# A change to a kernel

A Trainium2 kernel in raw Bass. Each change is traced through the code before it is run; then its result is given, and at the end why.

## The inputs

From the reference program:

~~~python
kernel_name = 'mk_conv_seq_d2_conv_nhwc384_r4_8acd6d'
~~~

The reference program's inputs, by name, type and shape:

~~~text
x: float32 [16, 16, 16, 96]
L0_conv_n1_g: float32 [96]
L0_conv_n1_b: float32 [96]
L0_conv_w_in: float32 [96, 192]
L0_conv_b_in: float32 [192]
L0_conv_k_conv: float32 [3, 3, 1, 192]
L0_conv_on_g: float32 [192]
L0_conv_on_b: float32 [192]
L0_conv_w_out: float32 [192, 96]
L0_conv_b_out: float32 [96]
L0_conv_n2_g: float32 [96]
L0_conv_n2_b: float32 [96]
L0_conv_w1: float32 [96, 384]
L0_conv_b1: float32 [384]
L0_conv_w2: float32 [384, 96]
L0_conv_b2: float32 [96]
L1_conv_norm1_scale: float32 [96]
L1_conv_norm1_bias: float32 [96]
L1_conv_Wu: float32 [96, 96]
L1_conv_bu: float32 [96]
L1_conv_Wg: float32 [96, 96]
L1_conv_bg: float32 [96]
L1_conv_A: float32 [96, 96]
L1_conv_norm2_scale: float32 [96]
L1_conv_norm2_bias: float32 [96]
L1_conv_mlp_w1: float32 [96, 384]
L1_conv_mlp_b1: float32 [384]
L1_conv_mlp_w2: float32 [384, 96]
L1_conv_mlp_b2: float32 [96]
~~~

## The kernel

This version passes the check below. Parts that the changes do not touch are left out, as marked.

~~~python
from contextlib import ExitStack
import concourse.bass as bass
from concourse import mybir
F32 = mybir.dt.float32
F32R = mybir.dt.float32r
ALU = mybir.AluOpType
ACT = mybir.ActivationFunctionType
IMAGES, SIDE, D = 16, 16, 96
INNER, HIDDEN, STEPS = 2 * D, 4 * D, 8
DECAY, GAIN = 0.6, 0.4
P = 128
TOKENS = SIDE * SIDE
TILES = IMAGES // 2
TILE = 2 * TOKENS
CHUNKS = TILE // P
HB = INNER - P
HJ = HIDDEN // P
ROW = SIDE + 1
IMG = ROW * ROW
LEAD = ROW + 1
TAPS = [(dy, dx) for dy in (-1, 0, 1) for dx in (-1, 0, 1)]
EPS0, EPS1 = 1e-5, 1e-6
COLS = (["n1_g", "n1_b", "b_inA", "b_inB"] + [f"kA{t}" for t in range(9)] + [f"kB{t}" for t in range(9)]
# ... lines 24 to 28 left out
def tile_known(t):
    return not isinstance(t, int) or 0 <= t < TILES
def is_last(t):
    return isinstance(t, int) and t == TILES - 1
def wait(engine, sem, count):
    if not isinstance(count, int) or count > 0:
        engine.wait_ge(sem, count)
def build(nc, x, cols_d, rows_d, w0_d, w1_d, mix_d, ident_d, out):
    x_d = x.rearrange("(t i p) f -> t p i f", i=2, p=P)
    out_d = out.rearrange("(t i p) f -> t p i f", i=2, p=P)
    with ExitStack() as ctx:
        def sb(name, cols, dt=F32, rows=P):
            return ctx.enter_context(nc.sbuf_tensor(name, [rows, cols], dt))
        def sem(name):
            return ctx.enter_context(nc.semaphore(name))
        bank = [ctx.enter_context(nc.psum_tensor(f"bank{b}", [P, 512], F32)) for b in range(8)]
# ... lines 45 to 47 left out
        w1 = sb("w1", 960)
        mix = sb("mix", 2 * TOKENS)
        ident = sb("ident", P)
        ones = sb("ones", P)
        onbA, onbB = sb("onbA", P), sb("onbB", P)
        wi_f, w1_f, m1_f, w3_f = sb("wi_f", 384), sb("w1_f", 384), sb("m1_f", 384), sb("w3_f", 288)
        wi_h, w1_h, m1_h, w3_h = (sb(n, c, F32R) for n, c in (("wi_h", 384), ("w1_h", 384), ("m1_h", 384), ("w3_h", 288)))
        wi_l, w1_l, m1_l, w3_l = (sb(n, c, F32R) for n, c in (("wi_l", 384), ("w1_l", 384), ("m1_l", 384), ("w3_l", 288)))
        woA_f, woB_f = sb("woA_f", D), sb("woB_f", D)
        woA, woB0, woB1 = sb("woA", D), sb("woB0", D), sb("woB1", D)
        a_i, a_half, wuT, wuai = sb("a_i", D), sb("a_half", D), sb("wuT", D), sb("wuai", D)
        bias = sb("bias", 16)
        brow = sb("brow", D)
        B = {n: bias[:, k:k + 1] for k, n in enumerate(
            ["inA", "inB", "b1_0", "b1_1", "b1_2", "m1_0", "m1_1", "m1_2", "u", "g", "u_neg_half", "g_half", "v_half"])}
        def col(name, n=P):
            k = COLS.index(name)
            return cols[0:n, k:k + 1]
        x_all = sb("x_all", TILES * CHUNKS * D)
        st1, mv1, rs1, ng1 = sb("st1", 24), sb("mv1", 8), sb("rs1", 4), sb("ng1", 4)
        st2, mv2, rs2, ng2 = sb("st2", 24), sb("mv2", 8), sb("rs2", 4), sb("ng2", 4)
        stm, mvm, rsm = sb("stm", 24), sb("mvm", 8), sb("rsm", 4)
        st3, mv3, rs3 = sb("st3", 24), sb("mv3", 8), sb("rs3", 4)
        st4, mv4, rs4, ng4 = sb("st4", 24), sb("mv4", 8), sb("rs4", 4), sb("ng4", 4)
        power, minus, eps0, eps1 = (sb(n, 4) for n in ("power", "minus", "eps0", "eps1"))
        xn1, xn2, xn3, xn4 = (sb(f"xn{k}", CHUNKS * D) for k in (1, 2, 3, 4))
        xc1, xc2, xc3, xc4 = (sb(f"xc{k}", TILE) for k in (1, 2, 3, 4))
        xh1, xh2, xh3, xh4 = (sb(f"xh{k}", TILE, F32R) for k in (1, 2, 3, 4))
        xl1, xl2, xl3, xl4 = (sb(f"xl{k}", TILE, F32R) for k in (1, 2, 3, 4))
        SPAN_A, SPAN_B = LEAD + 2 * IMG + LEAD, LEAD + IMG + LEAD
        pA, pB = sb("pA", SPAN_A), sb("pB", SPAN_B)
        cA, cB = sb("cA", (2 * SIDE + 1) * SIDE), sb("cB", TOKENS)
        local = sb("local", 2 * 2 * INNER)
        mixed = sb("mixed", 2 * 2 * INNER)
        mcA, mcB = sb("mcA", TILE), sb("mcB", TOKENS)
        xb, x2 = sb("xb", CHUNKS * D), sb("x2", CHUNKS * D)
        hid = sb("hid", HJ * TILE)
        th, nu, vh, q, h8 = (sb(n, TILE) for n in ("th", "nu", "vh", "q", "h8"))
        x4, x4b, y = sb("x4", CHUNKS * D), sb("x4b", CHUNKS * D), sb("y", CHUNKS * D)
        hid1 = sb("hid1", HJ * TILE)
        s = {n: sem(n) for n in (
            "cols_loaded", "ident_loaded", "rows_loaded", "w0_loaded", "w0_loaded2", "mix_loaded", "w1_loaded", "ones_set", "pads_zero", "prep", "prep_psum", "prep_high", "prep_low",
            "x_loaded", "bn1_step", "mv1_ready", "ln1_step", "xn1_ready", "trx_done", "x1_split", "x1_lo",
            "p_psum", "p_ready", "tap0_done", "conv_step", "cT_done", "local_ready", "mix_done", "mixed_ready",
            "bnm_step", "mvm_ready", "lnm_step", "mtr_done", "mc_ready", "wout_done", "xb_ready", "x2_ready",
            "bn2_step", "mv2_ready", "ln2_step", "xn2_ready", "x2b_ready", "tr2_done", "x2_split", "x2_lo",
            "hid_psum", "gelu_done", "w2_done", "x3_ready",
            "bn3_step", "mv3_ready", "ln3_step", "xn3_ready", "tr3_done", "x3_split", "x3_lo", "ugv_psum",
            "ugv_ready", "bits_set", "seeded", "step_done", "q_ready", "h8_ready", "trh_done", "x4_ready",
            "bn4_step", "mv4_ready", "ln4_step", "xn4_ready", "x4b_ready", "tr4_done", "x4_split", "x4_lo",
            "hid1_psum", "gelu1_done", "m2_done", "y_ready", "y_stored")}
        block = ctx.enter_context(nc.Block())
        def x_tile(t):
            return x_all[:, bass.ts(t, CHUNKS * D)]
        def half(h):
            return slice(h * TOKENS, (h + 1) * TOKENS)
        def rec(k, h):
            return bank[REC_BANK[2 * h + k % 2]][0:D, 0:TOKENS]
        def run(engine, body0, body1, turn, head=lambda i: None):
            for i in range(-2, 3):
                body0(i)
            with engine.Fori(3, TILES - 2) as i:
                body0(i)
            for i in range(TILES - 2, TILES + 1):
                body0(i)
                head(i)
            turn()
            body1(1)
            with engine.Fori(2, TILES - 2) as i:
                body1(i)
            for i in range(TILES - 2, TILES + 2):
                body1(i)
        def vgu_bank(t):
            return (2, 3, T_BANK) if isinstance(t, int) and t == 0 else M1_BANK
        def tap_views(k):
            dy, dx = TAPS[k]
            at = LEAD + dy * ROW + dx
            shifted = (pA[:, at:at + (2 * SIDE + 1) * ROW], pB[:, at:at + SIDE * ROW])
            return [(acc[:, :].rearrange("c (r w) -> c r w", w=SIDE),
                     src.rearrange("c (r w) -> c r w", w=ROW)[:, :, 0:SIDE])
                    for acc, src in zip((cA, cB), shifted)]
        @block.sync
        def _(sp):
# ... lines 131 to 133 left out
            def load_x(t):
                sp.wait_ge(s["x_loaded"], 16 * t)
                sp.dma_start(x_tile(t).rearrange("p (i f) -> p i f", i=2), x_d[t]).then_inc(s["x_loaded"], 16)
# ... lines 137 to 149 left out
        def _(pool):
# ... lines 151 to 156 left out
            def split_low(lo, v, hi):
                return pool.tensor_tensor(lo[0:D, :], v[0:D, :], hi[0:D, :].bitcast(F32), ALU.subtract)
            def inverse_std(rs, mv, eps, step, done):
                pool.tensor_tensor(rs[:, :], mv[:, 1:8:2], eps[:, :], ALU.add).then_inc(step, 1)
                pool.wait_ge(step, done + 1)
                pool.tensor_tensor(rs[:, :], rs[:, :], power[:, :], ALU.pow).then_inc(step, 1)
            def minus_mean(ng, mv, step):
                pool.tensor_tensor(ng[:, :], mv[:, 0:8:2], minus[:, :], ALU.mult).then_inc(step, 1)
            def normalize(xn, v, ng, rs, ready):
                for k in range(CHUNKS):
                    pool.tensor_scalar(xn[:, k * D:(k + 1) * D], v[:, k * D:(k + 1) * D], ng[:, k:k + 1],
                                       rs[:, k:k + 1], ALU.add, ALU.mult).then_inc(ready, 1)
            def add_row(res, v, row, ready):
                pool.tensor_tensor(res.rearrange("p (k c) -> p k c", c=D),
                                   v.rearrange("p (k c) -> p k c", c=D),
                                   row.unsqueeze(1).broadcast_to([P, CHUNKS, D]), ALU.add).then_inc(ready, 1)
            def setup2():
                for count, low, v, high in ((8, w3_l, w3_f, w3_h), (9, m1_l, m1_f, m1_h)):
                    pool.wait_ge(s["prep_high"], count)
                    pool.tensor_tensor(low[0:D, :], v[0:D, :], high[0:D, :].bitcast(F32), ALU.subtract)\
                        .then_inc(s["prep_low"], 1)
            def body0(i):
                n, f, c, m, g = i + 2, i + 1, i, i - 1, i - 2
                if tile_known(f):
                    pool.wait_ge(s["x1_split"], 2 * f + 2)
                    wait(pool, s["p_psum"], 2 * f)
                    split_low(xl1, xc1, xh1).then_inc(s["x1_lo"], 1)
                if tile_known(g):
                    add_row(x_tile(g), x2[:, :], rows[:, D:2 * D], s["x2b_ready"])
                if tile_known(n):
                    pool.wait_ge(s["mv1_ready"], 4 * n + 4)
                    wait(pool, s["xn1_ready"], 4 * n)
                    minus_mean(ng1, mv1, s["ln1_step"])
                    inverse_std(rs1, mv1, eps0, s["ln1_step"], 4 * n + 1)
                    pool.wait_ge(s["ln1_step"], 4 * n + 3)
                    pool.tensor_tensor(ng1[:, :], ng1[:, :], rs1[:, :], ALU.mult).then_inc(s["ln1_step"], 1)
                if tile_known(g):
                    pool.wait_ge(s["x2_split"], 2 * g + 2)
                    wait(pool, s["hid_psum"], 3 * g)
                    split_low(xl2, xc2, xh2).then_inc(s["x2_lo"], 1)
                if tile_known(m):
                    pool.wait_ge(s["mvm_ready"], 4 * m + 4)
                    inverse_std(rsm, mvm, eps0, s["lnm_step"], 2 * m)
                    if isinstance(i, int) and i == 1:
                        setup2()
                    pool.wait_ge(s["mv2_ready"], 4 * m + 4)
                    minus_mean(ng2, mv2, s["ln2_step"])
                    inverse_std(rs2, mv2, eps0, s["ln2_step"], 3 * m + 1)
                    wait(pool, s["tr2_done"], m)
                    pool.wait_ge(s["ln2_step"], 3 * m + 3)
                if tile_known(c):
                    pool.wait_ge(s["x_loaded"], 16 * c + 16)
                    if isinstance(i, int) and i == 0:
                        pool.wait_ge(s["prep"], PREP_BROW)
                    wait(pool, s["x2_ready"], 4 * c)
                    add_row(xb[:, :], x_tile(c), brow[:, :], s["xb_ready"])
                if tile_known(m):
                    normalize(xn2, x2, ng2, rs2, s["xn2_ready"])
            def ln3_std(n):
                if tile_known(n):
                    pool.wait_ge(s["mv3_ready"], 4 * n + 4)
                    wait(pool, s["xn3_ready"], 4 * n)
                    inverse_std(rs3, mv3, eps1, s["ln3_step"], 2 * n)
            def ln3_low(f):
                if tile_known(f):
                    pool.wait_ge(s["x3_split"], 2 * f + 2)
                    wait(pool, s["ugv_psum"], 3 * f)
                    split_low(xl3, xc3, xh3).then_inc(s["x3_lo"], 1)
            def head(i):
                if i == TILES - 2:
                    ln3_std(0)
                if i == TILES - 1:
                    ln3_low(0)
                    ln3_std(1)
            def turn():
                body0(TILES + 1)
                ln3_low(1)
                ln3_std(2)
            def body1(i):
# ... lines 236 to 251 left out
        def _(act):
# ... lines 253 to 255 left out
            def split_high(xc, xh, src, done):
                act.activation(xc, src, ACT.Copy).then_inc(done, 1)
                act.activation(xh, src, ACT.Copy).then_inc(done, 1)
            def setup2():
                act.wait_ge(s["prep"], PREP_BG)
                for name, source, scale in (("u_neg_half", "u", -0.5), ("g_half", "g", 0.5)):
                    act.activation(B[name][0:D], B[source][0:D], ACT.Copy, scale=scale).then_inc(s["prep_high"], 1)
                act.wait_ge(s["w1_loaded"], 16)
                act.wait_ge(s["prep_psum"], 6)
                act.activation(B["v_half"][0:D], bank[7][0:D, 2 * P:2 * P + 1], ACT.Copy, scale=0.5)\
                   .then_inc(s["prep_high"], 1)
                act.activation(w3_f[0:D, 0:2 * D], w1[0:D, 0:2 * D], ACT.Copy, scale=col("s3", D))\
                   .then_inc(s["prep_high"], 1)
                act.activation(wuai[0:D, :], bank[7][0:D, P:P + D], ACT.Copy, scale=0.5).then_inc(s["prep_high"], 1)
                act.activation(m1_f[0:D, :], w1[0:D, W1["m1"][0]:W1["m1"][1]], ACT.Copy, scale=col("s4", D))\
                   .then_inc(s["prep_high"], 1)
                act.wait_ge(s["prep_high"], 5)
                act.activation(w3_f[0:D, 2 * D:3 * D], wuai[0:D, :], ACT.Copy, scale=col("s3", D))\
                   .then_inc(s["prep_high"], 1)
                act.wait_ge(s["prep_high"], 7)
                act.activation(w3_h[0:D, :], w3_f[0:D, :], ACT.Copy).then_inc(s["prep_high"], 1)
                act.activation(m1_h[0:D, :], m1_f[0:D, :], ACT.Copy).then_inc(s["prep_high"], 1)
            def gelu0(g, banks):
                wait(act, s["w2_done"], g)
                for j in range(HJ):
                    act.wait_ge(s["hid_psum"], 3 * g + j + 1)
                    act.activation(hid[:, j * TILE:(j + 1) * TILE], bank[banks[j]][:, :], ACT.Gelu,
                                   bias=B[f"b1_{j}"]).then_inc(s["gelu_done"], 1)
            def split3(f):
                if tile_known(f):
                    act.wait_ge(s["tr3_done"], f + 1)
                    wait(act, s["x3_lo"], f)
                    wait(act, s["ugv_psum"], 3 * f)
                    split_high(xc3[0:D, :], xh3[0:D, :], bank[T_BANK][0:D, :], s["x3_split"])
            def normalize1(n):
                if not tile_known(n):
                    return
                act.wait_ge(s["ln1_step"], 4 * n + 4)
                act.wait_ge(s["x_loaded"], 16 * n + 16)
                wait(act, s["trx_done"], n)
                xt = x_tile(n)
                for k in range(CHUNKS):
                    act.activation(xn1[:, k * D:(k + 1) * D], xt[:, k * D:(k + 1) * D], ACT.Identity,
                                   bias=ng1[:, k:k + 1], scale=rs1[:, k:k + 1]).then_inc(s["xn1_ready"], 1)
            def padded_images(f):
                if not tile_known(f):
                    return
                act.wait_ge(s["p_psum"], 2 * f + 2)
                if isinstance(f, int) and f == 0:
                    act.wait_ge(s["pads_zero"], 4)
                    act.wait_ge(s["prep"], PREP_BIAS0)
                padded = (pA[:, LEAD:LEAD + 2 * IMG].rearrange("c (i r w) -> c i r w", i=2, w=ROW),
                          pB[:, LEAD:LEAD + IMG].rearrange("c (i r w) -> c i r w", i=1, w=ROW))
                for grp, psum in enumerate((bank[2][:, :], bank[3][:, 0:TOKENS])):
                    wait(act, s["conv_step"], 16 * f + grp - 1)
                    act.activation(padded[grp][:, :, 0:SIDE, 0:SIDE],
                                   psum.rearrange("c (i r w) -> c i r w", r=SIDE, w=SIDE),
                                   ACT.Identity, bias=B[("inA", "inB")[grp]]).then_inc(s["p_ready"], 1)
                for grp, (acc, src) in enumerate(tap_views(0)):
                    wait(act, s["cT_done"], 2 * f + grp - 1)
                    act.wait_ge(s["p_ready"], 2 * f + 1 + grp)
                    act.activation(acc, src, ACT.Copy, scale=col(("kA0", "kB0")[grp]))\
                       .then_inc(s["tap0_done"], 1)
            def body0(i):
                n, f, m, g = i + 2, i + 1, i - 1, i - 2
                if tile_known(m):
                    for k in range(2):
                        if k == 0:
                            act.wait_ge(s["cT_done"], 2 * m + 2)
                            wait(act, s["mix_done"], 2 * m)
                        act.activation(local[:, k * 384:(k + 1) * 384], bank[4 + k][:, 0:384],
                                       ACT.Copy).then_inc(s["local_ready"], 1)
                if isinstance(i, int) and i == TILES:
                    split3(0)
                if tile_known(f):
                    act.wait_ge(s["trx_done"], f + 1)
                    wait(act, s["x1_lo"], f)
                    wait(act, s["p_psum"], 2 * f)
                    split_high(xc1[0:D, :].rearrange("c (i p a) -> c i a p", i=2, a=2),
                               xh1[0:D, :].rearrange("c (i p a) -> c i a p", i=2, a=2),
                               bank[0][0:D, :].rearrange("c (i a p) -> c i a p", i=2, a=2), s["x1_split"])
                if tile_known(m):
                    wait(act, s["mtr_done"], m)
                    wait(act, s["mvm_ready"], 4 * m)
                    for a in range(2):
                        act.wait_ge(s["mix_done"], 2 * m + a + 1)
                        act.activation(mixed[:, a * 384:(a + 1) * 384], bank[4 + a][:, 0:384],
                                       ACT.Copy).then_inc(s["mixed_ready"], 1)
                if tile_known(g):
                    act.wait_ge(s["tr2_done"], g + 1)
                    wait(act, s["x2_lo"], g)
                    wait(act, s["hid_psum"], 3 * g)
                    split_high(xc2[0:D, :], xh2[0:D, :], bank[1][0:D, :], s["x2_split"])
                if tile_known(m):
                    act.wait_ge(s["mtr_done"], m + 1)
                    wait(act, s["wout_done"], m)
                    act.activation(mcA[:, :], bank[4][:, :], ACT.Copy).then_inc(s["mc_ready"], 1)
                    act.activation(mcB[:, :], bank[5][:, 0:TOKENS], ACT.Copy).then_inc(s["mc_ready"], 1)
                first_w_in = isinstance(i, int) and i == -1
                if first_w_in:
                    padded_images(f)
                else:
                    normalize1(n)
                if isinstance(i, int) and i == 1:
                    setup2()
                if isinstance(i, int) and i == TILES:
                    evac_ugv(0)
                    for k in range(2):
                        act.wait_ge(s["bits_set"], 2 * k + 2)
                        seed(0, k)
                if tile_known(g) and not is_last(g):
                    gelu0(g, (6, 7, 6))
                if not first_w_in:
                    padded_images(f)
                else:
                    normalize1(n)
            def evac_ugv(c):
# ... lines 373 to 379 left out
                act.activation(th[0:D, :], bank[g_bank][0:D, :], ACT.Tanh, bias=B["g_half"][0:D],
                               scale=0.5).then_inc(s["ugv_ready"], 1)
                act.wait_ge(s["ugv_psum"], 3 * c + 3)
                wait(act, s["h8_ready"], c)
                act.activation(nu[0:D, :], bank[u_bank][0:D, :], ACT.Identity, bias=B["u_neg_half"][0:D],
                               scale=-0.5).then_inc(s["ugv_ready"], 1)
                act.wait_ge(s["ugv_ready"], 3 * c + 1)
            def seed(c, k):
                if tile_known(c):
                    for h in range(2):
                        if k != 1:
                            wait(act, s["q_ready"], QS * c + (2 * k - 2 + h if k else h - 1))
                        act.activation(rec(k, h), vh[0:D, half(h)], ACT.Copy).then_inc(s["seeded"], 1)
            def turn():
                seed(0, 2)
                seed(0, 3)
                body0(TILES + 1)
                seed(0, 4)
                split3(1)
                seed(0, 5)
                seed(0, 6)
                gelu0(TILES - 1, M1_BANK)
                act.preload_act_table(ACT.Gelu_apprx_tanh)
            def body1(i):
                f, c, m, g = i + 1, i, i - 1, i - 2
                def gelu(j):
                    if tile_known(g):
                        if j == 0:
                            wait(act, s["m2_done"], g)
                        act.wait_ge(s["hid1_psum"], 3 * g + j + 1)
                        act.activation(hid1[:, j * TILE:(j + 1) * TILE], bank[M1_BANK[j]][:, :],
                                       ACT.Gelu_apprx_tanh, bias=B[f"m1_{j}"]).then_inc(s["gelu1_done"], 1)
# ... lines 412 to 432 left out
        def _(dve):
            def stats(st, mv, chunk, step, ready, t, between):
                for k in range(CHUNKS):
                    dve.bn_stats(st[:, 6 * k:6 * k + 6], chunk(k)).then_inc(step, 1)
                between(0)
                dve.wait_ge(step, 4 * t + 4)
                between(1)
                for k in range(CHUNKS):
                    dve.bn_aggr(mv[:, 2 * k:2 * k + 2], st[:, 6 * k:6 * k + 6]).then_inc(ready, 1)
            count = [0]
            def prep(instruction):
                count[0] += 1
                instruction.then_inc(s["prep"], 1)
                return count[0]
            def prep_now():
                return count[0]
            def split_weight(v, hi, lo, width, done):
                dve.wait_ge(s["prep"], done)
                high = prep(dve.tensor_copy(hi[0:D, 0:width], v[0:D, 0:width]))
                dve.wait_ge(s["prep"], high)
                return prep(dve.tensor_tensor(lo[0:D, 0:width], v[0:D, 0:width],
                                              hi[0:D, 0:width].bitcast(F32), ALU.subtract))
            def w0s(name, n=P):
                return w0[0:n, W0[name][0]:W0[name][1]]
            def w1s(name, n=P):
                return w1[0:n, W1[name][0]:W1[name][1]]
            def scaled(res, v, factor, scale2=None):
                return prep(dve.tensor_scalar(res, v, factor, scale2, ALU.mult, ALU.bypass if scale2 is None else ALU.mult))
            def setup_w_in():
                dve.wait_ge(s["cols_loaded"], 16)
                dve.wait_ge(s["w0_loaded"], 16)
                done = scaled(wi_f[0:D, :], w0s("w_in", D), col("n1_g", D))
                done = split_weight(wi_f, wi_h, wi_l, 384, done)
                assert done == PREP_WIN
            def setup0():
                dve.wait_ge(s["ones_set"], 1)
                scaled(onbA[:, :], ones[:, :], col("on_bA"))
                scaled(onbB[:, :], ones[:, :], col("on_bB"))
                scaled(woA_f[:, :], w0s("w_outA"), col("on_gA"))
                done = scaled(woB_f[:, :], w0s("w_outB"), col("on_gB"))
                assert done == PREP_WOUT
                dve.wait_ge(s["prep_psum"], 1)
                for k, name in enumerate(("inA", "inB", "b1_0", "b1_1", "b1_2")):
                    done = prep(dve.tensor_tensor(B[name], bank[4][:, k:k + 1],
                                                  col({"inA": "b_inA", "inB": "b_inB"}.get(name, name)), ALU.add))
                assert done == PREP_BIAS0
                dve.wait_ge(s["prep_psum"], 2)
                dve.wait_ge(s["rows_loaded"], 16)
                done = prep(dve.tensor_tensor(brow[:, :], bank[5][:, 0:D], rows[:, 0:D], ALU.add))
                assert done == PREP_BROW
                dve.wait_ge(s["prep_psum"], 3)
                dve.wait_ge(s["pads_zero"], 4)
                for res, v, lo, hi in ((woA, woA_f, 0, P), (woB0, woB_f, 0, HB), (woB1, woB_f, HB, P)):
                    done = prep(dve.scalar_tensor_tensor(out=res[lo:hi, :], in0=bank[6][lo:hi, 0:D],
                                                         scalar=-1.0 / INNER, in1=v[lo:hi, :],
                                                         op0=ALU.mult, op1=ALU.add))
                assert done == PREP_WOC
                done = scaled(w1_f[0:D, :], w0s("w1", D), col("n2_g", D))
                done = split_weight(w1_f, w1_h, w1_l, 384, done)
                assert done == PREP_W1
            def setup1():
# ... lines 494 to 499 left out
                dve.wait_ge(s["prep_psum"], 5)
                bu = prep(dve.tensor_tensor(B["u"][0:D], bank[6][0:D, 0:1], col("bu", D), ALU.add))
                assert bu == PREP_BU
                prep(dve.tensor_tensor(B["g"][0:D], bank[6][0:D, 1:2], col("bg", D), ALU.add))
                for j in range(HJ):
                    prep(dve.tensor_tensor(B[f"m1_{j}"], bank[6][:, 2 + j:3 + j], col(f"m1_{j}"), ALU.add))
                assert prep_now() == PREP_ALL
            def residual3(e, psum):
                dve.wait_ge(s["x2b_ready"], e + 1)
                dve.wait_ge(s["w2_done"], e + 1)
                dve.tensor_tensor(x_tile(e), psum[:, 0:384], x_tile(e), ALU.add).then_inc(s["x3_ready"], 1)
            def normalize(xn, v, mv, rs, ready):
                for k in range(CHUNKS):
                    dve.tensor_scalar(xn[:, k * D:(k + 1) * D], v[:, k * D:(k + 1) * D],
                                      mv[:, 2 * k:2 * k + 1], rs[:, k:k + 1],
                                      ALU.subtract, ALU.mult).then_inc(ready, 1)
            def ln3_stats(n, between=lambda h: None):
                dve.wait_ge(s["x3_ready"], n + 1)
                wait(dve, s["ln3_step"], 2 * n)
                wait(dve, s["xn3_ready"], 4 * n)
                xt = x_tile(n)
                stats(st3, mv3, lambda k: xt[:, k * D:(k + 1) * D], s["bn3_step"], s["mv3_ready"], n, between)
            def ln3_normalize(n):
                if tile_known(n):
                    dve.wait_ge(s["ln3_step"], 2 * n + 2)
                    wait(dve, s["tr3_done"], n)
                    normalize(xn3, x_tile(n), mv3, rs3, s["xn3_ready"])
            def head(i):
                if i == TILES - 2:
                    ln3_stats(0)
                if i == TILES - 1:
                    ln3_normalize(0)
                    ln3_stats(1)
            def body0(i):
                n, c, m, e = i + 2, i, i - 1, i - 3
                def tap(k, groups=(0, 1)):
                    if not tile_known(c):
                        return
                    for grp in groups:
                        acc, src = tap_views(k)[grp]
                        if k == 1:
                            dve.wait_ge(s["tap0_done"], 2 * c + 1 + grp)
                        else:
                            dve.wait_ge(s["conv_step"], 16 * c + 2 * k - 3 + grp)
                        dve.scalar_tensor_tensor(out=acc, in0=src, scalar=col(f"k{'AB'[grp]}{k}"), in1=acc,
                                                 op0=ALU.mult, op1=ALU.add).then_inc(s["conv_step"], 1)
                if isinstance(i, int) and i == -1:
                    setup_w_in()
                if tile_known(n):
                    dve.wait_ge(s["x_loaded"], 16 * n + 16)
                    wait(dve, s["ln1_step"], 4 * n)
                    xt = x_tile(n)
                    stats(st1, mv1, lambda k: xt[:, k * D:(k + 1) * D], s["bn1_step"], s["mv1_ready"], n,
                          between=lambda grp: tap(1, [grp]))
                else:
                    tap(1)
                if isinstance(i, int) and i == -1:
                    setup0()
                tap(2)
                tap(3)
                if tile_known(e):
                    residual3(e, bank[7])
                if isinstance(i, int) and i == 1:
                    setup1()
                tap(4)
                if tile_known(m):
                    dve.wait_ge(s["mixed_ready"], 2 * m + 2)
                    wait(dve, s["lnm_step"], 2 * m)
                    stats(stm, mvm, lambda k: mixed[:, (k % 2) * 384 + (k // 2) * INNER:(k % 2) * 384 + (k // 2 + 1) * INNER],
                          s["bnm_step"], s["mvm_ready"], m, between=lambda grp: tap(5, [grp]))
                else:
                    tap(5)
                tap(6)
                tap(7)
                if isinstance(i, int) and i == TILES:
                    ln3_normalize(1)
                if tile_known(m):
                    dve.wait_ge(s["xb_ready"], m + 1)
                    dve.wait_ge(s["lnm_step"], 2 * m + 2)
                    wait(dve, s["xn2_ready"], 4 * m)
                    wait(dve, s["x2b_ready"], m)
                    dve.wait_ge(s["wout_done"], m + 1)
                    for k in range(CHUNKS):
                        dve.scalar_tensor_tensor(out=x2[:, k * D:(k + 1) * D], in0=bank[1][:, k * D:(k + 1) * D],
                                                 scalar=rsm[:, k:k + 1], in1=xb[:, k * D:(k + 1) * D],
                                                 op0=ALU.mult, op1=ALU.add).then_inc(s["x2_ready"], 1)
                    tap(8, [0])
                    wait(dve, s["ln2_step"], 3 * m)
                    dve.wait_ge(s["x2_ready"], 4 * m + 4)
                    stats(st2, mv2, lambda k: x2[:, k * D:(k + 1) * D], s["bn2_step"], s["mv2_ready"], m,
                          between=lambda grp: tap(8, [1]) if grp else None)
                else:
                    tap(8)
            def step(c, k, halves=(0, 1)):
                if tile_known(c):
                    for h in halves:
                        dve.wait_ge(s["step_done"], 14 * c + 2 * k + h + 1)
                        dve.scalar_tensor_tensor(out=q[0:D, half(h)], in0=th[0:D, half(h)], scalar=1.0,
                                                 in1=rec(k, h), op0=ALU.add, op1=ALU.mult)\
                           .then_inc(s["q_ready"], 1)
            def first_q(c):
                dve.wait_ge(s["ugv_ready"], 3 * c + 3)
                dve.scalar_tensor_tensor(out=q[0:D, :], in0=th[0:D, :], scalar=1.0, in1=nu[0:D, :],
                                         op0=ALU.add, op1=ALU.mult).then_inc(s["q_ready"], 1)
            def last_h(c):
                wait(dve, s["trh_done"], c)
                dve.wait_ge(s["q_ready"], QS * c + QS)
                dve.scalar_tensor_tensor(out=h8[0:D, :], in0=nu[0:D, :], scalar=-2.0, in1=q[0:D, :],
                                         op0=ALU.mult, op1=ALU.add).then_inc(s["h8_ready"], 1)
            def turn():
                first_q(0)
                for k in range(3):
                    step(0, k)
                residual3(TILES - 2, bank[7])
                step(0, 3)
                step(0, 4)
                ln3_stats(2, between=lambda h: step(0, 5, [h]))
                step(0, 6)
                last_h(0)
                residual3(TILES - 1, bank[T_BANK])
                ln3_normalize(2)
            def body1(i):
# ... lines 622 to 624 left out
                if tile_known(m):
                    dve.wait_ge(s["trh_done"], m + 1)
                    wait(dve, s["xn4_ready"], 4 * m)
                    wait(dve, s["x4b_ready"], m)
                    dve.tensor_tensor(x4[:, :], bank[T_BANK][:, 0:384], x_tile(m), ALU.add).then_inc(s["x4_ready"], 1)
                    wait(dve, s["ln4_step"], 2 * m)
                    dve.wait_ge(s["x4_ready"], m + 1)
                    stats(st4, mv4, lambda k: x4[:, k * D:(k + 1) * D], s["bn4_step"], s["mv4_ready"], m,
                          between=lambda h: step(c, 0, [h]))
                else:
                    step(c, 0)
                step(c, 1)
                if tile_known(n):
                    ln3_stats(n, between=lambda h: step(c, 2, [h]))
                else:
                    step(c, 2)
# ... lines 641 to 651 left out
                if tile_known(g):
                    dve.wait_ge(s["x4b_ready"], g + 1)
                    wait(dve, s["y_stored"], 16 * g)
                    dve.wait_ge(s["m2_done"], g + 1)
                    dve.tensor_tensor(y[:, :], bank[V_BANK][:, 0:384], x4b[:, :], ALU.add).then_inc(s["y_ready"], 1)
                step(c, 5)
                ln3_normalize(n)
# ... lines 659 to 663 left out
        def _(pe):
            def wc0(name, lo=0, hi=None, n=P):
                a, b = W0[name]
                return w0[0:n, a + lo:b if hi is None else a + hi]
            def wc1(name, lo=0, hi=None, n=P):
                a, b = W1[name]
                return w1[0:n, a + lo:b if hi is None else a + hi]
            def setup_bias():
                pe.wait_ge(s["cols_loaded"], 16)
                pe.wait_ge(s["w0_loaded"], 16)
                pe.matmul(bank[4][:, 0:1], wc0("w_in", 0, 128, D), col("n1_b", D), start=True, stop=True)
                pe.matmul(bank[4][:, 1:2], wc0("w_in", 128, 256, D), col("n1_b", D), start=True, stop=False)
                pe.matmul(bank[4][:, 1:2], wc0("w_in", 256, 384, D), col("n1_b", D), start=False, stop=True)
                pe.wait_ge(s["w0_loaded2"], 16)
                for j in range(HJ):
                    last = pe.matmul(bank[4][:, 2 + j:3 + j], wc0("w1", j * P, (j + 1) * P, D), col("n2_b", D),
                                     start=True, stop=True)
                last.then_inc(s["prep_psum"], 1)
            def setup_w_out():
                pe.wait_ge(s["prep"], PREP_WOUT)
                pe.matmul(bank[5][:, 0:D], onbA[:, :], wc0("w_outA"), start=True, stop=False)
                pe.matmul(bank[5][:, 0:D], onbB[0:HB, :], wc0("w_outB", n=HB), start=False, stop=True)\
                  .then_inc(s["prep_psum"], 1)
                pe.matmul(bank[6][:, 0:D], ones[:, :], woA_f[:, :], start=True, stop=False)
                pe.matmul(bank[6][:, 0:D], ones[0:HB, :], woB_f[0:HB, :], start=False, stop=True)\
                  .then_inc(s["prep_psum"], 1)
            def setup1():
                pe.wait_ge(s["w1_loaded"], 16)
                pe.transpose(bank[7][0:D, 0:D], wc1("Wu", n=D), ident[0:D, 0:D]).then_inc(s["prep_psum"], 1)
                pe.matmul(bank[6][0:D, 0:1], wc1("Wu", n=D), col("c3", D), start=True, stop=True)
                pe.matmul(bank[6][0:D, 1:2], wc1("Wg", n=D), col("c3", D), start=True, stop=True)
                for j in range(HJ):
                    last = pe.matmul(bank[6][:, 2 + j:3 + j], wc1("m1", j * P, (j + 1) * P, D), col("c4", D),
                                     start=True, stop=True)
                last.then_inc(s["prep_psum"], 1)
            def setup2():
                pe.wait_ge(s["prep"], PREP_BU)
                pe.matmul(bank[7][0:D, P:P + D], wuT[0:D, :], a_i[0:D, :], start=True, stop=True)
                pe.matmul(bank[7][0:D, 2 * P:2 * P + 1], a_i[0:D, :], B["u"][0:D], start=True, stop=True)\
                  .then_inc(s["prep_psum"], 1)
            def transposes(dst, src, done):
                for k in range(CHUNKS):
                    last = pe.transpose(dst[0:D, k * P:(k + 1) * P], src[:, k * D:(k + 1) * D], ident[:, :])
                last.then_inc(done, 1)
            def three_passes(dst, wh, wl, xh, xl, first=True, last=True):
                pe.matmul(dst, wh, xh, start=first, stop=False)
                pe.matmul(dst, wh, xl, start=False, stop=False)
                return pe.matmul(dst, wl, xh, start=False, stop=last)
            def mlp1(g, j, psum):
                if j == 0:
                    pe.wait_ge(s["x2_lo"], g + 1)
                    pe.wait_ge(s["x2_split"], 2 * g + 2)
                    wait(pe, s["gelu_done"], 3 * g)
                w = slice(P * j, P * (j + 1))
                three_passes(psum[:, :], w1_h[0:D, w], w1_l[0:D, w], xh2[0:D, :], xl2[0:D, :])\
                    .then_inc(s["hid_psum"], 1)
            def mlp2(e, j, psum):
                pe.wait_ge(s["gelu_done"], 3 * e + max(j + 1, 2))
                for k in range(CHUNKS):
                    last = pe.matmul(psum[:, k * D:(k + 1) * D],
                                     hid[:, j * TILE + k * P:j * TILE + (k + 1) * P],
                                     wc0("w2", j * D, (j + 1) * D), start=(j == 0 and k == 0),
                                     stop=(j == HJ - 1), skip_group_check=True)
                if j == HJ - 1:
                    last.then_inc(s["w2_done"], 1)
            def ln3_transposes(f):
                pe.wait_ge(s["xn3_ready"], 4 * f + 4)
                if isinstance(f, int) and f == 1:
                    pe.wait_ge(s["ugv_ready"], 3)
                else:
                    wait(pe, s["x4_ready"], f - 1)
                transposes(bank[T_BANK], xn3, s["tr3_done"])
            def ugv(f, k):
                if k == 0:
                    pe.wait_ge(s["x3_lo"], f + 1)
                    pe.wait_ge(s["x3_split"], 2 * f + 2)
                    if isinstance(f, int) and f == 0:
                        pe.wait_ge(s["p_ready"], 2 * TILES)
                    else:
                        wait(pe, s["y_ready"], f - 2)
                w = slice((2, 1, 0)[k] * D, ((2, 1, 0)[k] + 1) * D)
                three_passes(bank[vgu_bank(f)[k]][0:D, :], w3_h[0:D, w], w3_l[0:D, w],
                             xh3[0:D, :], xl3[0:D, :]).then_inc(s["ugv_psum"], 1)
            def ln2_transposes(g):
                pe.wait_ge(s["xn2_ready"], 4 * g + 4)
                pe.wait_ge(s["x2_ready"], 4 * g + 4)
                transposes(bank[1], xn2, s["tr2_done"])
            def set_bits():
                for k in range(2):
                    if k == 0:
                        pe.wait_ge(s["mc_ready"], 2 * TILES)
                    else:
                        pe.wait_ge(s["ugv_ready"], 2)
                    for h in range(2):
                        pe.matmul(rec(k, h), a_half[0:D, :], xc1[0:D, half(h)], start=True, stop=True)\
                          .then_inc(s["bits_set"], 1)
            def rec_step(c, k):
                if tile_known(c):
                    for h in range(2):
                        pe.wait_ge(s["seeded"], 14 * c + 2 * k + h + 1)
                        pe.wait_ge(s["q_ready"], QS * c + max(2 * k + h, 1))
                        pe.matmul(rec(k, h), a_half[0:D, :], q[0:D, half(h)], start=False, stop=True,
                                  skip_group_check=True).then_inc(s["step_done"], 1)
            def body0(i):
                f, m, g, e = i + 1, i - 1, i - 2, i - 3
                if isinstance(i, int) and i == 1:
                    pe.wait_ge(s["prep"], PREP_WOC)
                if tile_known(e):
                    mlp2(e, 0, bank[7])
                if tile_known(m):
                    wait(pe, s["mc_ready"], 2 * m)
                    for grp, parts in enumerate((((0, cA, 0), (2, cA, 2 * P + SIDE)), ((1, cB, 0),))):
                        pe.wait_ge(s["conv_step"], 16 * m + 15 + grp)
                        for k in range(2):
                            for part, acc, at in parts:
                                last = pe.transpose(bank[4 + k][:, part * P:(part + 1) * P],
                                                    acc[:, at + k * P:at + (k + 1) * P], ident[:, :])
                        last.then_inc(s["cT_done"], 1)
                if isinstance(i, int) and i == -1:
                    setup_bias()
                if tile_known(f):
                    pe.wait_ge(s["xn1_ready"], 4 * f + 4)
                    wait(pe, s["x1_split"], 2 * f)
                    if isinstance(i, int) and i == -1:
                        pe.wait_ge(s["ident_loaded"], 16)
                    transposes(bank[0], xn1, s["trx_done"])
                if isinstance(i, int) and i == -1:
                    setup_w_out()
                if isinstance(i, int) and i == 1:
                    setup1()
                if tile_known(e):
                    mlp2(e, 1, bank[7])
                    mlp2(e, 2, bank[7])
                if isinstance(i, int) and i == TILES:
                    ln3_transposes(0)
                if tile_known(m):
                    pe.wait_ge(s["local_ready"], 2 * m + 2)
                    if isinstance(i, int) and i == 1:
                        pe.wait_ge(s["mix_loaded"], 16)
                    for a in range(2):
                        for k in range(2):
                            last = pe.matmul(bank[4 + a][:, 0:384],
                                             mix[:, k * TOKENS + a * P:k * TOKENS + (a + 1) * P],
                                             local[:, k * 384:(k + 1) * 384], start=(k == 0), stop=(k == 1))
                        last.then_inc(s["mix_done"], 1)
                if isinstance(i, int) and i == 1:
                    setup2()
                if tile_known(g):
                    ln2_transposes(g)
                if tile_known(m):
                    pe.wait_ge(s["mixed_ready"], 2 * m + 2)
                    for im in range(2):
                        for a in range(2):
# ... lines 817 to 826 left out
                if tile_known(f):
                    pe.wait_ge(s["x1_lo"], f + 1)
                    pe.wait_ge(s["x1_split"], 2 * f + 2)
                    if isinstance(i, int) and i == -1:
                        pe.wait_ge(s["prep"], PREP_WIN)
                    wait(pe, s["p_ready"], 2 * f)
                    three_passes(bank[2][:, :], wi_h[0:D, 0:P], wi_l[0:D, 0:P], xh1[0:D, :], xl1[0:D, :])\
                        .then_inc(s["p_psum"], 1)
                    for im in range(2):
                        w = slice(P * (im + 1), P * (im + 2))
                        x_ = slice(TOKENS * im, TOKENS * (im + 1))
                        last = three_passes(bank[3][:, 0:TOKENS], wi_h[0:D, w], wi_l[0:D, w], xh1[0:D, x_],
                                            xl1[0:D, x_], first=(im == 0), last=(im == 1))
                    last.then_inc(s["p_psum"], 1)
                if tile_known(m):
                    pe.wait_ge(s["mc_ready"], 2 * m + 2)
# ... lines 843 to 885 left out
            def ln4_transposes(m):
                pe.wait_ge(s["xn4_ready"], 4 * m + 4)
                pe.wait_ge(s["x4_ready"], m + 1)
                if tile_known(m + 2):
                    pe.wait_ge(s["x3_split"], 2 * (m + 2) + 2)
                transposes(bank[T_BANK], xn4, s["tr4_done"])
            def body1(i):
                f, c, m, g = i + 1, i, i - 1, i - 2
                def m1(j):
                    if tile_known(g):
                        if j == 0:
                            pe.wait_ge(s["x4_lo"], g + 1)
                            pe.wait_ge(s["x4_split"], 2 * g + 2)
                        if tile_known(c):
                            pe.wait_ge(s["ugv_ready"], 3 * c + j + 1)
                        elif j == 0:
                            pe.wait_ge(s["y_ready"], g)
                        w = slice(P * j, P * (j + 1))
                        three_passes(bank[M1_BANK[j]][:, :], m1_h[0:D, w], m1_l[0:D, w], xh4[0:D, :], xl4[0:D, :])\
                            .then_inc(s["hid1_psum"], 1)
                def m2(j):
                    if tile_known(g):
                        pe.wait_ge(s["gelu1_done"], 3 * g + j + 1)
                        for k in range(CHUNKS):
                            last = pe.matmul(bank[V_BANK][:, k * D:(k + 1) * D],
                                             hid1[:, j * TILE + k * P:j * TILE + (k + 1) * P],
                                             wc1("m2", j * D, (j + 1) * D), start=(j == 0 and k == 0),
                                             stop=(j == HJ - 1), skip_group_check=True)
                        if j == HJ - 1:
                            last.then_inc(s["m2_done"], 1)
# ... lines 916 to 950 left out
QS = 2 * STEPS - 1
T_BANK = 0
V_BANK = 6
M1_BANK = (V_BANK, 7, 1)
REC_BANK = (4, 2, 5, 3)
PREP_WIN = 3
PREP_WOUT = 7
PREP_BIAS0 = 12
PREP_BROW = 13
PREP_WOC = 16
PREP_W1 = 19
PREP_WUT = 22
PREP_BU = 23
PREP_BG = 24
PREP_ALL = PREP_BG + HJ
VECTORS = {
# ... lines 967 to 969 left out
def kernel(**inputs):
# ... lines 971 to 975 left out
    def put(name, v):
        cols[:len(v), COLS.index(name)] = v
    def put_inner(name, v):
        k = {"k": lambda g: name.replace("?", g)}["k"]
        put(k("A"), v[:P])
        put(k("B"), np.concatenate([v[P:], v[P:]]))
# ... lines 982 to 1006 left out
    w1[:, 672:960] = a["L1_conv_mlp_w2"].reshape(HJ, P, D).transpose(1, 0, 2).reshape(P, HJ * D)
    at = np.arange(SIDE)
    both_ways = GAIN * DECAY ** np.abs(at[:, None] - at[None, :]) * (1 + (at[:, None] == at[None, :]))
    eye = np.eye(SIDE)
# ... lines 1011 to 1015 left out
    args = [nc.dram_tensor(f"in_{n}", v.shape, F32, kind="ExternalInput").ap() for n, v in arrays.items()]
    out = nc.dram_tensor("out", (IMAGES * P, 2 * D), F32, kind="ExternalOutput").ap()
# ... lines 1018 to 1021 left out
~~~

## The check

Each version is built for the chip and then run in the instruction-level simulator with its race detector on. The run must end, and the outputs must be finite and agree with the reference within bounds. A version can fail by a data race, a semaphore race, a deadlock, NaN or inf, wrong values, a read of memory that it has not written, or a refusal by the build. The simulator fills memory that was never written with NaN and refuses most reads of bytes that still belong to an earlier tile.

## Change 1, to the kernel above

~~~diff
--- before.py
+++ after.py
@@ -76,7 +76,7 @@
         xl1, xl2, xl3, xl4 = (sb(f"xl{k}", TILE, F32R) for k in (1, 2, 3, 4))
         SPAN_A, SPAN_B = LEAD + 2 * IMG + LEAD, LEAD + IMG + LEAD
         pA, pB = sb("pA", SPAN_A), sb("pB", SPAN_B)
-        cA, cB = sb("cA", (2 * SIDE + 1) * SIDE), sb("cB", TOKENS)
+        cA, cB, tap1B = sb("cA", (2 * SIDE + 1) * SIDE), sb("cB", TOKENS), sb("tap1B", TOKENS)
         local = sb("local", 2 * 2 * INNER)
         mixed = sb("mixed", 2 * 2 * INNER)
         mcA, mcB = sb("mcA", TILE), sb("mcB", TOKENS)
@@ -88,7 +88,7 @@
         s = {n: sem(n) for n in (
             "cols_loaded", "ident_loaded", "rows_loaded", "w0_loaded", "w0_loaded2", "mix_loaded", "w1_loaded", "ones_set", "pads_zero", "prep", "prep_psum", "prep_high", "prep_low",
             "x_loaded", "bn1_step", "mv1_ready", "ln1_step", "xn1_ready", "trx_done", "x1_split", "x1_lo",
-            "p_psum", "p_ready", "tap0_done", "conv_step", "cT_done", "local_ready", "mix_done", "mixed_ready",
+            "p_psum", "p_ready", "tap0_done", "tap1_product", "tap1_done", "convA_step", "convB_step", "cT_done", "local_ready", "mix_done", "mixed_ready",
             "bnm_step", "mvm_ready", "lnm_step", "mtr_done", "mc_ready", "wout_done", "xb_ready", "x2_ready",
             "bn2_step", "mv2_ready", "ln2_step", "xn2_ready", "x2b_ready", "tr2_done", "x2_split", "x2_lo",
             "hid_psum", "gelu_done", "w2_done", "x3_ready",
@@ -205,6 +205,9 @@
                     wait(pool, s["tr2_done"], m)
                     pool.wait_ge(s["ln2_step"], 3 * m + 3)
                 if tile_known(c):
+                    pool.wait_ge(s["tap0_done"], 2 * c + 2)
+                    pool.wait_ge(s["tap1_product"], c + 1)
+                    pool.tensor_tensor(cB[:, :], cB[:, :], tap1B[:, :], ALU.add).then_inc(s["tap1_done"], 1)
                     pool.wait_ge(s["x_loaded"], 16 * c + 16)
                     if isinstance(i, int) and i == 0:
                         pool.wait_ge(s["prep"], PREP_BROW)
@@ -307,7 +310,7 @@
                 padded = (pA[:, LEAD:LEAD + 2 * IMG].rearrange("c (i r w) -> c i r w", i=2, w=ROW),
                           pB[:, LEAD:LEAD + IMG].rearrange("c (i r w) -> c i r w", i=1, w=ROW))
                 for grp, psum in enumerate((bank[2][:, :], bank[3][:, 0:TOKENS])):
-                    wait(act, s["conv_step"], 16 * f + grp - 1)
+                    wait(act, s[("convA_step", "convB_step")[grp]], (8, 7)[grp] * f)
                     act.activation(padded[grp][:, :, 0:SIDE, 0:SIDE],
                                    psum.rearrange("c (i r w) -> c i r w", r=SIDE, w=SIDE),
                                    ACT.Identity, bias=B[("inA", "inB")[grp]]).then_inc(s["p_ready"], 1)
@@ -316,6 +319,9 @@
                     act.wait_ge(s["p_ready"], 2 * f + 1 + grp)
                     act.activation(acc, src, ACT.Copy, scale=col(("kA0", "kB0")[grp]))\
                        .then_inc(s["tap0_done"], 1)
+                wait(act, s["tap1_done"], f)
+                act.activation(tap1B[:, :].rearrange("c (r w) -> c r w", w=SIDE), tap_views(1)[1][1], ACT.Copy,
+                               scale=col("kB1")).then_inc(s["tap1_product"], 1)
             def body0(i):
                 n, f, m, g = i + 2, i + 1, i - 1, i - 2
                 if tile_known(m):
@@ -537,12 +543,17 @@
                         return
                     for grp in groups:
                         acc, src = tap_views(k)[grp]
-                        if k == 1:
-                            dve.wait_ge(s["tap0_done"], 2 * c + 1 + grp)
+                        if (k, grp) == (1, 0):
+                            dve.wait_ge(s["tap0_done"], 2 * c + 1)
+                        elif (k, grp) == (2, 1):
+                            dve.wait_ge(s["tap1_done"], c + 1)
+                        elif grp == 0:
+                            dve.wait_ge(s["convA_step"], 8 * c + k - 1)
                         else:
-                            dve.wait_ge(s["conv_step"], 16 * c + 2 * k - 3 + grp)
+                            dve.wait_ge(s["convB_step"], 7 * c + k - 2)
                         dve.scalar_tensor_tensor(out=acc, in0=src, scalar=col(f"k{'AB'[grp]}{k}"), in1=acc,
-                                                 op0=ALU.mult, op1=ALU.add).then_inc(s["conv_step"], 1)
+                                                 op0=ALU.mult, op1=ALU.add)\
+                           .then_inc(s[("convA_step", "convB_step")[grp]], 1)
                 if isinstance(i, int) and i == -1:
                     setup_w_in()
                 if tile_known(n):
@@ -550,12 +561,13 @@
                     wait(dve, s["ln1_step"], 4 * n)
                     xt = x_tile(n)
                     stats(st1, mv1, lambda k: xt[:, k * D:(k + 1) * D], s["bn1_step"], s["mv1_ready"], n,
-                          between=lambda grp: tap(1, [grp]))
+                          between=lambda h: tap(1 + h, [0]))
                 else:
-                    tap(1)
+                    tap(1, [0])
+                    tap(2, [0])
                 if isinstance(i, int) and i == -1:
                     setup0()
-                tap(2)
+                tap(2, [1])
                 tap(3)
                 if tile_known(e):
                     residual3(e, bank[7])
@@ -773,7 +785,7 @@
                 if tile_known(m):
                     wait(pe, s["mc_ready"], 2 * m)
                     for grp, parts in enumerate((((0, cA, 0), (2, cA, 2 * P + SIDE)), ((1, cB, 0),))):
-                        pe.wait_ge(s["conv_step"], 16 * m + 15 + grp)
+                        pe.wait_ge(s[("convA_step", "convB_step")[grp]], (8, 7)[grp] * (m + 1))
                         for k in range(2):
                             for part, acc, at in parts:
                                 last = pe.transpose(bank[4 + k][:, part * P:(part + 1) * P],
~~~

### Trace

1. Hunks in order.
 - Buffers: adds `tap1B`, [128, 256] F32, 1 KiB per partition.
 - Semaphores: `conv_step` goes; `tap1_product`, `tap1_done`, `convA_step`, `convB_step` come.
 - GpSimd `body0`: in the `tile_known(c)` block, adds `cB = cB + tap1B` with waits on `tap0_done` and `tap1_product`, incrementing `tap1_done`.
 - ScalarE `padded_images`: the waits before writing `pA`, `pB` become `convA_step >= 8f` and `convB_step >= 7f`; a new activation writes `tap1B` from `pB` scaled by `kB1`.
 - VectorE `tap`: tap 1 of group B is dropped, and tap 2 of B waits on `tap1_done`; the other waits are recounted on two semaphores.
 - VectorE `body0`: `between` runs `tap(1 + h, [0])`; later `tap(2, [1])`, then `tap(3)`.
 - TensorE: the transposes of `cA`, `cB` wait on `8(m+1)` and `7(m+1)`.

2. Buffer and space. `tap1B` adds 1 KiB per partition, which is small growth, so no sum is taken. `tap1B` is written in full (16 x 16 elements of 256) by `act.activation(tap1B[:, :].rearrange(...))` before Pool reads it, since `pool.wait_ge(s["tap1_product"], c + 1)` follows that write. All operands of the Pool add are in SBUF, so the Trainium skill's rule that GpSimd cannot access PSUM is not touched. Closed.

3. Counts on group A. Taps 1 to 8 give 8 increments per tile. Tap k waits `8 * c + k - 1`: for c = 0, tap 2 waits 1 and tap 8 waits 7; for c = 3, tap 2 waits 25; for c = 7, tap 8 waits 63. Tap 1 waits `tap0_done >= 2c + 1`. TensorE waits `8(m+1)`: 8 for m = 0, 64 for m = 7. `padded_images` at f = 1 waits 8, all A taps of tile 0. These agree.

4. Counts on group B. Taps 2 to 8 on VectorE give 7 increments. Tap 3 waits `7c + 1`, tap 8 waits `7c + 6`; TensorE waits `7(m+1)`. At c = 7 tap 8 waits 55 and the end is 56. These agree.

5. Does ScalarE overwrite `pB` or `tap1B` too early? `pB` of tile f is written after `convB_step >= 7f`; the seventh B tap of f-1 follows its tap 2, which waits `tap1_done >= f`, and that follows the Pool add, which waited for `tap1_product >= f`, so the earlier product has finished reading `pB`. `tap1B` itself is guarded by `wait(act, s["tap1_done"], f)`. The read of `pB` follows `act.wait_ge(s["p_ready"], 2 * f + 1 + grp)` with grp = 1, and the pads follow `pads_zero >= 4` at f = 0. Closed.

6. Does Pool's in-place add on `cB` race? The tap-0 write is covered by `tap0_done >= 2c + 2`. VectorE's next writer of `cB` waits `tap1_done >= c + 1`. The previous tile's transposes are ordered before the tap-0 write by `wait(act, s["cT_done"], 2 * f + grp - 1)`. Closed.

7. Where does the new Pool add stand in Pool's stream? In `body0(i)` the order is: the split of f; `add_row` of g; the ln1 work of n; the split of g; then the `tile_known(m)` block with `pool.wait_ge(s["mvm_ready"], 4 * m + 4)` and `pool.wait_ge(s["mv2_ready"], 4 * m + 4)`; only then the `tile_known(c)` block holding the add. Here m = i - 1 and c = i. So Pool must see statistics of tile i - 1 before it adds for tile i. The question is whether VectorE delivers them without that add.

8. VectorE's order in `body0(i)`: st1 statistics with A taps 1 and 2; `tap(2, [1])`, which waits `tap1_done >= c + 1`; `tap(3)`; residual; `tap(4)`; then `stats(stm, mvm, ...)` for m = i - 1, whose `bn_aggr` increments `mvm_ready`. The mvm increments of tile i - 1 therefore stand behind a wait on the Pool add of tile i.

9. First trips by hand. At i = -2 and -1, c is negative, so there are no taps and no Pool add. At i = 0, c = 0 and m = -1: Pool skips the m block. Its ln1 wait for n = 2 is `mv1_ready >= 12`, produced by VectorE's st1 statistics, whose `between` taps are A only and need `tap0_done >= 1` and `convA_step >= 1`; ScalarE supplied tap 0 of tile 0 in its `body0(-1)`. Pool then adds, `tap1_done` becomes 1, and `tap(2, [1])` of tile 0 proceeds with its wait of 1. This trip completes on the printed lines.

10. At i = 1, c = 1 and m = 0. Pool passes the f = 2 split and the n = 3 statistics (`mv1_ready >= 16`), then stops at `pool.wait_ge(s["mvm_ready"], 4)`. VectorE passes its st1 statistics and A taps 1 and 2 of tile 1, then stops at `dve.wait_ge(s["tap1_done"], 2)`. `tap1_done` is 1; its second increment is the Pool add with c = 1, behind the `mvm_ready` wait. `mvm_ready` is 0; its first increments come from `stats(stm, ...)` with m = 0, issued in VectorE's `body0(1)` after `tap(4)`.

11. Could another line break the cycle? `mvm_ready` is incremented only through `stats(stm, mvm, ...)` among the printed lines, and `tap1_done` only by the new Pool add. The left-out parts of `body1` and `turn` come later in each stream and cannot release either wait. Each engine takes its own stream in order, so a blocked wait keeps back what follows. Even past this wait, `mv2_ready >= 4` would close a second cycle, since `stats(st2, ...)` follows `tap(7)` on VectorE. Before the change, VectorE's taps needed nothing from Pool's add position, so the m block could stand first.

12. Remaining place: any use of `conv_step` in the left-out lines is not visible, and no verdict rests on it.

13. Weighing: the counts and buffer ordering hold, and no race was found ahead of trip 1. The cycle between Pool at `mvm_ready >= 4` and VectorE at `tap1_done >= 2` does not depend on timing. The forecast is that the run stops at i = 1 with Pool and VectorE waiting on each other.

Verdict before the run: it deadlocks (chance of passing: 3 in 100).

### Result

The version deadlocked.

~~~text
DeadlockException: Deadlock detected!
simulate(): machine quiescent with 46 timeline(s) still parked — deadlock:
  core 0 I-1324: parked on SemWait { wait: SyncWait { sync_type: semaphore, id: 125, ant_name: Some("tap1_done"), wait_mode: sem_ge_imm, wait_value: Some(2), wait_reg: None }, receive_overhead_ns: 7 }
  core 0 I-145: parked on SemWait { wait: SyncWait { sync_type: semaphore, id: 133, ant_name: Some("mvm_ready"), wait_mode: sem_ge_imm, wait_value: Some(4), wait_reg: None }, receive_overhead_ns: 35 }
[cut]
~~~

## Trying a fix

Step 10 found this fault. `tap1_done` with wait value 2 is VectorE's stop before tap 2 of group B; `mvm_ready` with 4 is GpSimd's stop ahead of the add. The repair must issue the add before GpSimd's `tile_known(m)` waits; the message is cut there.

~~~diff
--- before.py
+++ after.py
@@ -182,4 +182,8 @@
                     wait(pool, s["p_psum"], 2 * f)
                     split_low(xl1, xc1, xh1).then_inc(s["x1_lo"], 1)
+                if tile_known(c):
+                    pool.wait_ge(s["tap0_done"], 2 * c + 2)
+                    pool.wait_ge(s["tap1_product"], c + 1)
+                    pool.tensor_tensor(cB[:, :], cB[:, :], tap1B[:, :], ALU.add).then_inc(s["tap1_done"], 1)
                 if tile_known(g):
                     add_row(x_tile(g), x2[:, :], rows[:, D:2 * D], s["x2b_ready"])
@@ -206,7 +210,4 @@
                     pool.wait_ge(s["ln2_step"], 3 * m + 3)
                 if tile_known(c):
-                    pool.wait_ge(s["tap0_done"], 2 * c + 2)
-                    pool.wait_ge(s["tap1_product"], c + 1)
-                    pool.tensor_tensor(cB[:, :], cB[:, :], tap1B[:, :], ALU.add).then_inc(s["tap1_done"], 1)
                     pool.wait_ge(s["x_loaded"], 16 * c + 16)
                     if isinstance(i, int) and i == 0:
~~~

The add now needs only `padded_images(c)`, which ScalarE runs in `body0(i - 1)`, and the split of f. Neither needs VectorE past its tap 2 of group B in trip i, so both `mvm_ready` and `mv2_ready` can follow. Counts, operands and buffers stay the same. The remaining risk is a dependence in a left-out line, or a fault that the early stop hid; neither appears in the printed lines, so a pass is likely. Chance of passing: 92 in 100.

The patched version passed the check.

The pass confirms that the earlier add cures the fault without undoing any part of the change; the patched version was not run on a chip. The first cause's "must issue the add before" is too strong: placing VectorE's group B taps after `stats(st2, ...)` would also break the cycle by the printed order (not run). GpSimd's ln1 work and split of g now follow the add.

## Why change 1 failed

Each engine meets its waits in program order, so a wait whose release lies behind another engine's blocked wait, and the reverse, can never be met; the rule comes from the code's own streams and semaphores. Before the change VectorE did tap 1 of group B itself, so GpSimd's statistics block could stand before its `tile_known(c)` block. The cycle does not depend on timing, so a chip would hang too (not run).

The trace in hindsight. The forecast was right. Steps 7, 8 and 10 decided it, and they hold. Recounted: 8 increments per tile on `convA_step` and 7 on `convB_step`, with last tap waits of 63 and 55, as stated. The second cycle of step 11, through `mv2_ready`, has the same shape, and the patched version is free of both, since the add stands ahead of the whole statistics block. The doubt in step 12 over unseen uses of `conv_step` is settled by the patched version, which keeps the renamed semaphores and passes.

To carry over. When part of one engine's dependent chain moves to another engine, check which waits stand before the moved instruction in its new stream, and whether their increments lie, directly or through other engines, behind a wait for its result; run the first trip in which both blocks are active.
